# A change to a kernel

A Trainium2 kernel in raw Bass. Each change is traced through the code before it is run; then its result is given, and at the end why.

## The inputs

From the reference program:

~~~python
kernel_name = 'mk_decoder_postln_d1_seqx_r8_180b69'
~~~

The reference program's inputs, by name, type and shape:

~~~text
x: float32 [4, 256, 256]
ctx_2048: float32 [4, 256, 256]
L0_attn_W_K: float32 [16, 128, 256]
L0_attn_W_Q: float32 [16, 128, 256]
L0_attn_W_V: float32 [16, 128, 256]
L0_attn_W_O: float32 [256, 2048]
L0_xattn_q_w: float32 [256, 256]
L0_xattn_q_b: float32 [256]
L0_xattn_k_w: float32 [256, 256]
L0_xattn_k_b: float32 [256]
L0_xattn_v_w: float32 [256, 256]
L0_xattn_v_b: float32 [256]
L0_xattn_k_img_w: float32 [256, 256]
L0_xattn_k_img_b: float32 [256]
L0_xattn_v_img_w: float32 [256, 256]
L0_xattn_v_img_b: float32 [256]
L0_xattn_o_w: float32 [256, 256]
L0_xattn_o_b: float32 [256]
L0_xattn_norm_q_w: float32 [256]
L0_xattn_norm_k_w: float32 [256]
L0_xattn_norm_k_img_w: float32 [256]
L0_ffn_gate_w: float32 [256, 8]
L0_ffn_gate_b: float32 [8]
L0_ffn_w1: float32 [8, 256, 1024]
L0_ffn_b1: float32 [8, 1024]
L0_ffn_w2: float32 [8, 1024, 256]
L0_ffn_b2: float32 [8, 256]
~~~

## The kernel

This version passes the check below. Parts that the changes do not touch are left out, as marked.

~~~python
import concourse.bass as bass
from concourse import mybir
from contextlib import ExitStack
def build_decoder_layer(nc, xT_d, x_d, w_attn_d, ctxT_d, w_x_d, qb_d, kb_d, vb_d, ob_d, nq_d, nk_d,
                        gate_w_d, gate_b_d, w1_d, b1_d, w2_d, b2_d, xs_d, ys_d, out_d):
    f32 = mybir.dt.float32
    f32r = mybir.dt.float32r
    bf16 = mybir.dt.bfloat16
    u32 = mybir.dt.uint32
    i32 = mybir.dt.int32
    ALU = mybir.AluOpType
    ACT = mybir.ActivationFunctionType
    AX = mybir.AxisListType
    P = 128
    D = 256
    DC = D // P
    B = x_d.shape[1] // 2
    TT = x_d.shape[1]
    N = TT * P
    S = N // B
    PAIRS = w_attn_d.shape[0]
    H = 2 * PAIRS
    DH = P
    STEPS = H * B
    XH = 16
    XD = D // XH
    ITEMS = XH * B
    E = w1_d.shape[0]
    F = w1_d.shape[3]
    FC = F // P
    SCALE = float(DH) ** -0.5
    XSCALE = float(XD) ** -0.5
    MASKED = 1e10 * SCALE
    LN_EPS = 1e-5
    RMS_EPS = 1e-6
    PART = 512
    BIG = 3.0e38
    RSQRT_SEED = 1597463007.0
    AWAY = 4.0 * E * N
    CAP = N
    ctx = ExitStack()
    with ctx:
        def sem(name):
            return ctx.enter_context(nc.semaphore(name))
        def sb(stack, name, shape, dt=f32):
            return stack.enter_context(nc.sbuf_tensor(name, shape, dt))
# ... lines 47 to 49 left out
        mv = sb(ctx, "mv", [P, TT, 2])
        rstd = sb(ctx, "rstd", [P, TT])
        shift = sb(ctx, "shift", [P, TT])
        warm = sb(ctx, "warm", [P, 1])
        nt_a = sb(ctx, "nt_a", [P, TT])
        nt_b = sb(ctx, "nt_b", [P, TT])
        nt_c = sb(ctx, "nt_c", [P, TT])
        eps_ln = sb(ctx, "eps_ln", [P, 1])
        eps_rms = sb(ctx, "eps_rms", [P, 1])
        kss = sb(ctx, "kss", [P, TT])
        qss = sb(ctx, "qss", [P, TT])
        krs = sb(ctx, "krs", [P, TT])
        qrs = sb(ctx, "qrs", [P, TT])
        ctxT = sb(ctx, "ctxT", [P, DC, N])
        w_x = sb(ctx, "w_x", [P, 4, DC, D])
# ... lines 65 to 83 left out
        before = sb(ctx, "before", [P, P], bf16)
# ... lines 85 to 107 left out
        QT = [sb(s1, f"QT{i}", [P, N]) for i in range(2)]
        KT = [sb(s1, f"KT{i}", [P, N]) for i in range(2)]
        V = sb(s1, "V", [P, TT, 2 * DH])
        Sm = [sb(s1, f"Sm{i}", [P, 384]) for i in range(2)]
        Pr = [sb(s1, f"Pr{i}", [P, 384]) for i in range(2)]
        PT = [sb(s1, f"PT{i}", [P, 384]) for i in range(2)]
# ... lines 114 to 121 left out
        QA = [sb(s2, f"QA{i}", [P, XH // 2, S], f32r) for i in range(2)]
        QB = [sb(s2, f"QB{i}", [P, XH // 2, S], f32r) for i in range(2)]
# ... lines 124 to 131 left out
        XK = [XK0, XK1]
# ... lines 133 to 155 left out
        bank = [ctx.enter_context(nc.psum_tensor(f"bank{i}", [P, 512], f32)) for i in range(8)]
# ... lines 157 to 163 left out
        ps_xt = bank[6:8]
        names = """x_in0 x_in1 acc_in wqk_in0 wqk_in1 wv_in wo_in misc_in
            x0_written slots_zeroed
            zeroed ident_ready mask_ready x_split wqk_hi_ready wqk_split wv_hi_ready wv_split wo_hi_ready wo_split
            qk_done qk_evac v_done v_evac s_done s_masked exp_done rinv_ready p_norm pt_done pt_evac
            pv_done zhi_ready zlo_ready o_done o_added chain
            x1_ready xt_done xt_evac
            xk_done xv_done k_ready k_ss v_ready q_done q_ready q_ss
            pool_step krs_ready stats_ready rstd_ready weights_ready stack_ready stk_done stk_evac_act stk_evac_dve qzero_ready vzero_ready vd_ready
            xs_done xmax_ready xexp_done xrinv_ready xp_norm xpt_done xpt_evac xpv_done xz_evac
            xo_done xbias_ready xo_added
            x2_ready x2t_done x2t_evac g_in g_done sub_ready gexp_done sel_ready rank_done rank_read slots_ready cum_ready
            xs_written w_in0 w_in1 b2_in xg_in xgt_done xgt_ready h_done h_gelu h_hi_ready h_split w2_hi_ready w2_split y_done y_evac y_stored
            ylo_in yhi_in0 yhi_in1 yhi_in2 yhi_in3 yhi_in4 yhi_in5 yhi_in6 yhi_in7 var_ready root_ready factors_ready out_ready out_written""".split()
        s = {n: sem(n) for n in names}
        block = ctx.enter_context(nc.Block())
        def pairs_loop(eng, body):
            body(0, first_pair=True)
            with eng.Fori(1, PAIRS - 1) as p:
                body(p)
            body(PAIRS - 1, last_pair=True)
        ROUNDS = [(0, TT - 2), (TT - 2, TT)]
        H_PARTS = (0, 3, 6)
        NP = len(H_PARTS)
        STACK_AT = (6, 7, 8, 9, 11, 12, 13, 14)
# ... lines 189 to 200 left out
        def _(sp):
            half = N // 2
            sp.dma_start(xT_raw[:, :, 0:half], xT_d[:, :, 0:half]).then_inc(s["x_in0"], 16)
            sp.dma_start(w_raw[:, 0, :], w_attn_d[0, :, 0, :]).then_inc(s["wqk_in0"], 16)
            sp.dma_start(xT_raw[:, :, half:N], xT_d[:, :, half:N]).then_inc(s["x_in1"], 16)
            sp.dma_start(w_raw[:, 2, :], w_attn_d[0, :, 2, :]).then_inc(s["wv_in"], 16)
            sp.dma_start(w_raw[:, 1, :], w_attn_d[0, :, 1, :]).then_inc(s["wqk_in1"], 16)
# ... lines 208 to 214 left out
            sp.dma_start(w_raw[:, 1, :], w_attn_d[1, :, 1, :]).then_inc(s["wqk_in1"], 16)
            sp.dma_start(ctxT[:, :, :], ctxT_d).then_inc(s["misc_in"], 16)
            sp.dma_start(w_x[:, :, :, :], w_x_d).then_inc(s["misc_in"], 16)
            sp.dma_start(vb_col[:, :], vb_d).then_inc(s["misc_in"], 16)
            for n, row in enumerate((qb_d, kb_d, ob_d, nq_d, nk_d)):
                sp.dma_start(rows_bc[:, n, :], row.partition_broadcast(P)).then_inc(s["misc_in"], 16)
            sp.dma_start(gate_w[:, :, :], gate_w_d).then_inc(s["g_in"], 16)
            sp.dma_start(gate_b[:, :], gate_b_d.partition_broadcast(P)).then_inc(s["g_in"], 16)
# ... lines 223 to 270 left out
        def _(pool):
# ... lines 272 to 300 left out
            def split(part, hi, lo, hi_sem, hi_count, done):
                pool.nop(nofuse=True)
                g.tensor_copy(hi[:, :], w_raw[:, part, :]).then_inc(hi_sem, 1)
                pool.wait_ge(hi_sem, hi_count)
                g.tensor_tensor(lo[:, :], w_raw[:, part, :], hi[:, :].bitcast(f32), ALU.subtract).then_inc(done, 1)
            def split_wo(p, first_pair=False):
                pool.wait_ge(s["wo_in"], 16 * p + 16)
                if not first_pair:
                    pool.wait_ge(s["o_done"], TT * p)
                split(3, wo_hi, wo_lo, s["wo_hi_ready"], p + 1, s["wo_split"])
# ... lines 311 to 334 left out
            def stepped(ins):
                pool_steps[0] += 1
                ins.then_inc(s["pool_step"], 1)
                pool.wait_ge(s["pool_step"], pool_steps[0])
            def stack_make(u):
                b, k, j = u // 4, u // 2 % 2, u % 2
                t = 2 * b + j
                src, r = (k_tok, krs) if k == 0 else (q_tok, qrs)
                pool.wait_ge(s["krs_ready"], 1)
                if u >= 1:
                    pool.wait_ge(s["stack_ready"], u)
                stepped(g.tensor_scalar(kn[:, :], src[:, t, :], r[:, t:t + 1], None, ALU.mult))
                stepped(g.tensor_tensor(kn[:, :], kn[:, :], rows_bc[:, 4 - k, :], ALU.mult))
                if u >= 2:
                    pool.wait_ge(s["stk_done"], 2 * u - 2)
                hi, lo, whole = stack_parts(u, kn)
                stepped(g.tensor_copy(hi, whole))
                g.tensor_tensor(lo, whole, hi.bitcast(f32), ALU.subtract).then_inc(s["stack_ready"], 1)
            def rsqrt(dst, src, scale, eps, a, z):
                x, xh, y, t = nt_a[:, a:z], nt_c[:, a:z], dst[:, a:z], nt_b[:, a:z]
                stepped(g.tensor_scalar(x, src, scale, eps, ALU.mult, ALU.add))
                stepped(g.tensor_scalar(xh, x, -0.5, None, ALU.mult))
                stepped(g.tensor_scalar(y.bitcast(i32), x.bitcast(i32), -0.5, RSQRT_SEED, ALU.mult, ALU.add))
                for _ in range(3):
                    stepped(g.tensor_tensor(t, y, y, ALU.mult))
                    stepped(g.tensor_tensor(t, t, xh, ALU.mult))
                    stepped(g.tensor_scalar(t, t, 1.5, None, ALU.add))
                    stepped(g.tensor_tensor(y, y, t, ALU.mult))
            def q_scale(a, z):
                pool.wait_ge(s["q_ss"], z)
                rsqrt(qrs, qss[:, a:z], 1.0 / D, RMS_EPS, a, z)
                stepped(g.tensor_scalar(qrs[:, a:z], qrs[:, a:z], XSCALE, None, ALU.mult))
            stack_make(0)
            stack_make(1)
            pool.wait_ge(s["o_added"], STEPS)
            for i in range(2):
                g.memset(Vd[i][:, :, :, :], 0.0).then_inc(s["vzero_ready"], 1)
            pool.wait_ge(s["vzero_ready"], 2)
            def v_blocks(b):
                if b >= 2:
                    pool.wait_ge(s["xpv_done"], XH * (b - 1))
                pool.wait_ge(s["v_ready"], 2 * b + 2)
                for kc in range(2):
                    for u in range(2):
                        blocks = Vd[b % 2][:, kc, 8 * u:8 * u + 8, :].rearrange("p h n -> p (h n)")
                        diag = bass.AP(blocks.tensor, blocks.offset, [blocks.ap[0], [P + XD, 8], [1, XD]])
                        src = v_tok[:, 2 * b + kc, u * P:(u + 1) * P].rearrange("p (h d) -> p h d", h=8)
                        g.tensor_copy(diag, src).then_inc(s["vd_ready"], 1)
# ... lines 383 to 399 left out
            pool.wait_ge(s["stats_ready"], 1)
            rsqrt(rstd, mv[:, 0:TT - 2, 1], 1.0, LN_EPS, 0, TT - 2)
            pool.sem_inc(s["rstd_ready"], 1)
            pool.wait_ge(s["slots_zeroed"], 16 * (2 * E - 1))
# ... lines 404 to 431 left out
        def o_bank(p, t):
            return ps_v if isinstance(p, int) and p == PAIRS - 1 and t >= 3 and t % 2 == 1 else ps_o
        def stack_reads(n):
            batch, m = n // 8, n % 8
            return (6 * batch + (m // 2 + 1 if m < 4 else m - 1), 6 * batch + ((m + 1) // 2 if m < 4 else m - 1))
        @block.tensor
        def _(pe):
            mm = nc.tensor.matmul
            def three(out, lh, ll, rh, rl, start, stop):
                mm(out, lh, rh, start=start, stop=False)
                mm(out, lh, rl, start=False, stop=False)
                return mm(out, ll, rh, start=False, stop=stop)
# ... lines 444 to 475 left out
            def transposes(i, buf, fill=False):
                pe.wait_ge(s["p_norm"], i + 1)
                if not fill:
                    pe.wait_ge(s["pt_evac"], i)
                for k in range(3):
                    last = nc.tensor.transpose(ps_t[:, k * P:(k + 1) * P], Pr[buf][:, k * P:(k + 1) * P], ident[:, :])
                last.then_inc(s["pt_done"], 1)
            def pv(p, st, fill=False):
                hh, b = st // B, st % B
                i = 8 * p + st
                pe.wait_ge(s["v_evac"], TT * p + 2 * b + 2)
                pe.wait_ge(s["pt_evac"], i + 1)
                if not fill:
                    pe.wait_ge(s["zlo_ready"], i)
                mm(ps_z[:, 0:S], V[:, 2 * b, hh * DH:(hh + 1) * DH], PT[st % 2][:, 0:S], start=True, stop=False)
                mm(ps_z[:, P:S], V[:, 2 * b + 1, hh * DH:(hh + 1) * DH], PT[st % 2][:, S:S + P],
                   start=False, stop=True).then_inc(s["pv_done"], 1)
            def o_unit(p, t, fill=False):
                if t == 0:
                    pe.wait_ge(s["wo_split"], p + 1)
                pe.wait_ge(s["zlo_ready"], 8 * p + 5 + t // 2)
                ps = o_bank(p, t)
                if isinstance(p, int) and p == PAIRS - 1 and t >= 3:
                    pe.wait_ge(s["k_ready"], TT)
                    pe.wait_ge(s["o_added"], TT * p + t - 1)
                elif not fill:
                    pe.wait_ge(s["o_added"], TT * p + t)
                for hh in range(2):
                    last = three(ps[:, 0:D], z_hi[:, hh, t * P:(t + 1) * P], z_lo[:, hh, t * P:(t + 1) * P],
                                 wo_hi[:, hh * D:(hh + 1) * D], wo_lo[:, hh * D:(hh + 1) * D], hh == 0, hh == 1)
                last.then_inc(s["o_done"], 1)
            def xk_unit(t):
                pe.wait_ge(s["misc_in"], 16 * 8)
                pe.wait_ge(s["v_evac"], TT * PAIRS)
                if t >= 1:
                    pe.wait_ge(s["k_ready"], t)
                for c in range(DC):
                    last = mm(ps_v[:, 0:D], ctxT[:, c, t * P:(t + 1) * P], w_x[:, 1, c, :],
                              start=c == 0, stop=c == DC - 1)
                last.then_inc(s["xk_done"], 1)
            def xv_unit(t):
                pe.wait_ge(s["qk_evac"], 4 * H)
                if t >= 2:
                    pe.wait_ge(s["v_ready"], t - 1)
                for c in range(DC):
                    last = mm(ps_qk[t % 2][:, 0:D], ctxT[:, c, t * P:(t + 1) * P], w_x[:, 2, c, :],
                              start=c == 0, stop=c == DC - 1)
                last.then_inc(s["xv_done"], 1)
# ... lines 524 to 549 left out
                        v_unit(*v_tiles[1])
                    if last_pair and 2 <= st < 6:
                        xk_unit(2 * (st - 2) + 1)
                    if o_tiles:
                        o_unit(*o_tiles[1])
                    if started:
                        pv(prev_p, prev, fill=first_pair and st == 1)
            pe.wait_ge(s["x_split"], 2)
            for u in range(2):
                qk_unit(0, 0, u, fill=True)
            pe.wait_ge(s["x_split"], 4)
            for u in range(2, 4):
                qk_unit(0, 0, u)
            for t in range(4):
                v_unit(0, t, fill=True)
            pe.wait_ge(s["ident_ready"], 7)
            pairs_loop(pe, attend)
            transposes(STEPS - 1, 1)
            def stack_half(n):
                u, q = n // 2, n % 2
                pe.wait_ge(s["stack_ready"], u + 1)
                if n < 2:
                    pe.wait_ge(s["v_ready"], TT)
                else:
                    pe.wait_ge(s["stk_evac_act"], stack_reads(n - 2)[0])
                    if n > 2:
                        pe.wait_ge(s["stk_evac_dve"], stack_reads(n - 2)[1])
                for hp in range(4 * q, 4 * q + 4):
                    last = nc.tensor.transpose(ps_stack[q][:, (hp % 4) * P:(hp % 4 + 1) * P],
                                               stack[u % 2][:, 2 * hp:2 * hp + 2, :]
                                               .rearrange("p a n -> p (a n)").bitcast(f32), ident[:, :])
                last.then_inc(s["stk_done"], 1)
            def xt_unit(t):
                pe.wait_ge(s["x1_ready"], t + 1)
                if t >= 2:
                    pe.wait_ge(s["xt_evac"], t - 1)
                for c in range(DC):
                    last = nc.tensor.transpose(ps_s[t % 2][:, c * P:(c + 1) * P], acc[:, t, c * P:(c + 1) * P],
                                               ident[:, :])
                last.then_inc(s["xt_done"], 1)
            def q_unit(t):
                pe.wait_ge(s["xt_evac"], t + 1)
                ps = bank[4 + t % 2] if t < 4 else bank[5]
                if t == 2 or t == 3:
                    pe.wait_ge(s["q_ready"], t - 1)
                elif t >= 4:
                    pe.wait_ge(s["q_ready"], t)
                for c in range(DC):
                    last = mm(ps[:, 0:D], xT1[:, c, t * P:(t + 1) * P], w_x[:, 0, c, :],
                              start=c == 0, stop=c == DC - 1)
                last.then_inc(s["q_done"], 1)
            def x_scores(j):
                b, h = j // XH, j % XH
                if h == 0:
                    pe.wait_ge(s["stk_evac_act"], stack_reads(8 * b + 7)[0])
                    pe.wait_ge(s["stk_evac_dve"], stack_reads(8 * b + 7)[1])
                if j >= 2:
                    pe.wait_ge(s["xexp_done"], j - 1)
                q_ = (QA, QB)[h % 2][b % 2]
                for qt in range(2):
                    last = mm(ps_s[j % 2][:, qt * S:(qt + 1) * S], q_[:, h // 2, qt * P:(qt + 1) * P],
                              XK[b % 2][:, h // 2, :], start=True, stop=True)
                last.then_inc(s["xs_done"], 1)
            def x_transposes(j):
                pe.wait_ge(s["xp_norm"], j + 1)
                if j >= 2:
                    pe.wait_ge(s["xpt_evac"], j - 1)
                for kc in range(2):
                    for qt in range(2):
                        last = nc.tensor.transpose(ps_xt[j % 2][:, kc * S + qt * P:kc * S + (qt + 1) * P],
                                                   xP[j % 3][:, qt, kc * P:(kc + 1) * P], ident[:, :])
                last.then_inc(s["xpt_done"], 1)
            def x_pv(j):
                b, h = j // XH, j % XH
                g = j // 8
                if h == 0:
                    pe.wait_ge(s["vd_ready"], 4 * b + 4)
                pe.wait_ge(s["xpt_evac"], j + 1)
                if h % 8 == 0:
                    if g < 2:
                        pe.wait_ge(s["q_ready"], 4 if g == 0 else TT)
                    else:
                        pe.wait_ge(s["xz_evac"], g - 1)
                for kc in range(2):
                    last = mm(bank[4 + g % 2][:, 0:S], Vd[b % 2][:, kc, h, :], xPT[j % 2][:, kc, :],
                              start=h % 8 == 0 and kc == 0, stop=h % 8 == 7 and kc == 1)
                last.then_inc(s["xpv_done"], 1)
            def xo_unit(t):
                b = t // 2
                pe.wait_ge(s["xz_evac"], 2 * b + 2)
                pe.wait_ge(s["stk_evac_act"], stack_reads(8 * min(b + 1, B - 1) + 7)[0])
                pe.wait_ge(s["stk_evac_dve"], stack_reads(8 * min(b + 1, B - 1) + 7)[1])
                if b == B - 1:
                    pe.wait_ge(s["rank_read"], 1)
                for c in range(DC):
                    last = mm(ps_stack[t % 2][:, 0:D], xz[b % 2][:, c, (t % 2) * P:(t % 2 + 1) * P], w_x[:, 3, c, :],
                              start=c == 0, stop=c == DC - 1)
                last.then_inc(s["xo_done"], 1)
            def x2t_unit(v):
                pe.wait_ge(s["x2_ready"], 2 * v + 2)
                if v >= 2:
                    pe.wait_ge(s["x2t_evac"], v - 1)
                for t in (2 * v, 2 * v + 1):
                    for c in range(DC):
                        at = (t % 2 * DC + c) * P
                        last = nc.tensor.transpose(ps_stack[v % 2][:, at:at + P], acc[:, t, c * P:(c + 1) * P], ident[:, :])
                last.then_inc(s["x2t_done"], 1)
            def gate_unit(r):
                t0, t1 = ROUNDS[r]
                pe.wait_ge(s["x2t_evac"], t1 // 2)
                pe.wait_ge(s["g_in"], 16 * 3)
                for t in range(t0, t1):
                    for c in range(DC):
                        last = mm(ps_stack[0][:, t * E:(t + 1) * E], xT1[:, c, t * P:(t + 1) * P], gate_w[:, c, :],
                                  start=c == 0, stop=c == DC - 1)
                last.then_inc(s["g_done"], 1)
            def rank_unit(r):
                t0, t1 = ROUNDS[r]
                end = t1 + 1 if r else t1
                pe.wait_ge(s["sel_ready"], r + 1)
                out = ps_stack[1]
                out = out[:, 0:(TT + 1) * E].rearrange("p (t e) -> p t e", e=E)
                mm(out[:, t0:end, :], before[:, :], sel[:, t0:end, :],
                   start=True, stop=False)
                for t in range(end - 1):
                    a = max(t + 1, t0)
                    last = mm(out[:, a:end, :], ones_bf[:, :], sel[:, t:t + 1, :].to_broadcast([P, end - a, E]),
                              start=False, stop=t == end - 2)
                last.then_inc(s["rank_done"], 1)
            o_unit(PAIRS - 1, 2)
            pv(PAIRS - 1, 7)
            for t in range(3, TT):
                o_unit(PAIRS - 1, t)
            for n in range(4):
                stack_half(n)
            for t in range(TT):
                xt_unit(t)
                if 1 <= t < 5:
                    q_unit(t - 1)
            for n in range(4, 8):
                stack_half(n)
            for j in range(ITEMS):
                b, h = j // XH, j % XH
                x_scores(j)
                if j >= 2:
                    x_transposes(j - 2)
                if b == 0 and h in (0, 2, 4, 6):
                    q_unit(4 + h // 2)
                if b >= 1 and h == 4:
                    xo_unit(2 * b - 2)
                    xo_unit(2 * b - 1)
                if b + 1 < B and h in STACK_AT:
                    if h == STACK_AT[0] and b >= 1:
                        pe.wait_ge(s["xo_added"], 2 * b)
                    stack_half(8 * (b + 1) + STACK_AT.index(h))
                if b == B - 1:
                    if h == 9:
                        x2t_unit(0)
                    if h == 10:
                        x2t_unit(1)
                        x2t_unit(2)
                    if h == 12:
                        gate_unit(0)
                if j >= 3:
                    x_pv(j - 3)
            x_transposes(ITEMS - 2)
            x_pv(ITEMS - 3)
            x_transposes(ITEMS - 1)
            rank_unit(0)
            x_pv(ITEMS - 2)
            x_pv(ITEMS - 1)
            xo_unit(TT - 2)
            xo_unit(TT - 1)
            x2t_unit(TT // 2 - 1)
            gate_unit(1)
            rank_unit(1)
            pe.wait_ge(s["cum_ready"], 1)
            def xg_transposes(count_in):
                pe.wait_ge(s["xg_in"], count_in)
                for c in range(DC):
                    last = nc.tensor.transpose(bank[4][:, c * P:(c + 1) * P], xg[:, c * P:(c + 1) * P], ident[:, :])
                last.then_inc(s["xgt_done"], 1)
            xg_transposes(16)
            lo = 0
            for e in range(E):
                w1e = w1[e % 2]
                hi = pe.value_load(cum_i[0:1, e:e + 1], min_val=1, max_val=3 * E)
                pe.wait_ge(s[f"w_in{e % 2}"], 32 * (e // 2 + 1))
                with pe.Fori(lo, hi) as i:
                    pe.wait_ge(s["xgt_ready"], i + 1)
                    for f in range(FC):
                        pe.wait_ge(s["h_gelu"], i * FC + f + FC - 3)
                        for c in range(DC):
                            last = mm(bank[f % 4][:, 0:P], w1e[:, c, f * P:(f + 1) * P], xgT[:, c, :],
                                      start=c == 0, stop=c == DC - 1)
                        last.then_inc(s["h_done"], 1)
                    xg_transposes(i * 16 + 32)
# ... lines 747 to 756 left out
        def _(act):
            A = nc.scalar.activation
            def qk_evac(p, hh, u):
                act.wait_ge(s["qk_done"], 8 * p + 4 * hh + u + 1)
                dst = (QT if u % 2 == 0 else KT)[hh][:, u // 2 * 512:u // 2 * 512 + 512]
                A(dst, ps_qk[u % 2][:, :], ACT.Copy, scale=1.0 if u % 2 == 0 else -SCALE).then_inc(s["qk_evac"], 1)
            def v_evac(p, t):
                act.wait_ge(s["v_done"], TT * p + t + 1)
                A(V[:, t, :], ps_v[:, 0:D], ACT.Copy).then_inc(s["v_evac"], 1)
            def z_high(p, st):
                hh, b = st // B, st % B
                act.wait_ge(s["pv_done"], 8 * p + st + 1)
                A(z_hi[:, hh, b * S:(b + 1) * S], ps_z[:, 0:S], ACT.Copy).then_inc(s["zhi_ready"], 1)
            def exps(p, st, first_pair):
                buf = st % 2
                act.wait_ge(s["s_masked"], 8 * p + st + 1)
                if not (first_pair and st < 2):
                    act.wait_ge(s["pt_done"], 8 * p + st - 1)
                A(Pr[buf][:, 0:P], Sm[buf][:, 0:P], ACT.Exp, bias=nmax[buf][:, 0:1], scale=-1.0,
                  accum_out=rsum[buf][:, 0:1])
                A(Pr[buf][:, P:384], Sm[buf][:, P:384], ACT.Exp, bias=nmax[buf][:, 1:2], scale=-1.0,
                  accum_out=rsum[buf][:, 1:2]).then_inc(s["exp_done"], 1)
            def k_squares(t):
                act.wait_ge(s["k_ready"], t + 1)
                if t >= 1:
                    act.wait_ge(s["k_ss"], t)
                A(junk[:, :], k_tok[:, t, :], ACT.Square, accum_out=kss[:, t:t + 1]).then_inc(s["k_ss"], 1)
            def xv_evac(t):
                act.wait_ge(s["xv_done"], t + 1)
                A(v_tok[:, t, :], ps_qk[t % 2][:, 0:D], ACT.Copy).then_inc(s["v_ready"], 1)
# ... lines 787 to 812 left out
            z_high(PAIRS - 1, 6)
            def stack_read(n):
                b, k, j, q = n // 8, n // 4 % 2, n // 2 % 2, n % 2
                cols = slice(j * P, (j + 1) * P)
                if k == 0 and q == 1:
                    return
                act.wait_ge(s["stk_done"], n + 1)
                if n == 4:
                    act.wait_ge(s["qzero_ready"], 4)
                dst, rows = (XK, slice(0, P)) if k == 0 else (QA, slice(0, P // 2))
                A(dst[b % 2][rows, 4 * q:4 * q + 4, cols], ps_stack[q][rows, :].rearrange("p (a n) -> p a n", a=4),
                  ACT.Copy).then_inc(s["stk_evac_act"], 1)
            def q_squares(t):
                act.wait_ge(s["q_ready"], t + 1)
                if t >= 1:
                    act.wait_ge(s["q_ss"], t)
                else:
                    act.wait_ge(s["k_ss"], TT)
                A(junk[:, :], q_tok[:, t, :], ACT.Square, accum_out=qss[:, t:t + 1]).then_inc(s["q_ss"], 1)
            def xt_evac(t):
                act.wait_ge(s["xt_done"], t + 1)
                A(xT1[:, :, t * P:(t + 1) * P], ps_s[t % 2][:, 0:D].rearrange("p (c n) -> p c n", c=DC),
                  ACT.Copy).then_inc(s["xt_evac"], 1)
            def x_exps(j):
                act.wait_ge(s["xmax_ready"], j + 1)
                if j >= 3:
                    act.wait_ge(s["xpt_done"], j - 2)
                for qt in range(2):
                    last = A(xP[j % 3][:, qt, :], ps_s[j % 2][:, qt * S:(qt + 1) * S], ACT.Exp,
                             bias=xnmax[j % 3][:, qt:qt + 1], accum_out=xrsum[j % 3][:, qt:qt + 1])
                last.then_inc(s["xexp_done"], 1)
            def xpt_evac(j):
                act.wait_ge(s["xpt_done"], j + 1)
                if j >= 2:
                    act.wait_ge(s["xpv_done"], j - 1)
                A(xPT[j % 2][:, :, :], ps_xt[j % 2][:, :].rearrange("p (a n) -> p a n", a=2), ACT.Copy)\
                    .then_inc(s["xpt_evac"], 1)
            def xz_evac(g):
                b = g // 2
                act.wait_ge(s["xpv_done"], 8 * (g + 1))
                if b >= 2:
                    act.wait_ge(s["xo_done"], 2 * (b - 1))
                A(xz[b % 2][:, g % 2, :], bank[4 + g % 2][:, 0:S], ACT.Identity, bias=vb_col[:, g % 2:g % 2 + 1])\
                    .then_inc(s["xz_evac"], 1)
            def x2t_evac(v):
                act.wait_ge(s["x2t_done"], v + 1)
                A(xT1[:, :, 2 * v * P:(2 * v + 2) * P].rearrange("p c (t n) -> p t c n", t=2),
                  ps_stack[v % 2][:, :].rearrange("p (t c n) -> p t c n", t=2, c=DC), ACT.Copy).then_inc(s["x2t_evac"], 1)
            def gate_exp():
                act.wait_ge(s["sub_ready"], 1)
                A(probs[:, :, :], logits[:, :, :], ACT.Exp).then_inc(s["gexp_done"], 1)
            def norm_root(count, a, z):
                act.wait_ge(s["var_ready"], count)
                A(rstd[:, a:z], mv[:, a:z, 1], ACT.Sqrt, bias=eps_ln[:, 0:1]).then_inc(s["root_ready"], 1)
            z_high(PAIRS - 1, 7)
            act.wait_ge(s["k_ss"], TT)
            A(krs[:, :], kss[:, :], ACT.Sqrt, scale=1.0 / D, bias=eps_rms[:, 0:1]).then_inc(s["root_ready"], 1)
            stack_read(0)
            norm_root(1, 0, TT // 2)
            stack_read(2)
            norm_root(2, TT // 2, TT)
            act.wait_ge(s["misc_in"], 16 * 8)
            for t in range(TT):
                xt_evac(t)
                if t == 2:
                    q_squares(0)
                    q_squares(1)
                    act.wait_ge(s["q_ss"], 2)
                    A(qrs[:, 0:2], qss[:, 0:2], ACT.Sqrt, scale=1.0 / D, bias=eps_rms[:, 0:1])\
                        .then_inc(s["root_ready"], 1)
                    A(warm[:, :], eps_rms[:, :], ACT.Exp)
            for n in range(4, 8):
                stack_read(n)
            for j in range(ITEMS):
                b, h = j // XH, j % XH
                if j >= 2:
                    xpt_evac(j - 2)
                x_exps(j)
                if b == 0 and h in (1, 3, 5, 7):
                    if h == 1:
                        q_squares(2)
                        q_squares(3)
                    q_squares(4 + h // 2)
                if b + 1 < B and h - 1 in STACK_AT:
                    stack_read(8 * (b + 1) + STACK_AT.index(h - 1))
                if b == B - 1:
                    if h in (10, 11):
                        x2t_evac(h - 10)
                    if h == 11:
                        x2t_evac(2)
                if j >= 10 and (j - 3) % 8 == 7:
                    xz_evac((j - 10) // 8)
            xpt_evac(ITEMS - 2)
            xpt_evac(ITEMS - 1)
            xz_evac(2 * B - 1)
            norm_root(3, TT - 2, TT)
            x2t_evac(TT // 2 - 1)
            gate_exp()
            act.wait_ge(s["cum_ready"], 1)
            act.wait_ge(s["g_in"], 16 * 3)
            def w2_high(e):
                act.wait_ge(s[f"w_in{e % 2}"], 32 * (e // 2 + 1))
                for f in range(0, FC, 2):
                    last = A(w2_hi[e % 2][:, f:f + 2, :], w2[e % 2][:, f:f + 2, :], ACT.Copy)
                last.then_inc(s["w2_hi_ready"], 1)
            w2_high(0)
            lo = 0
            for e in range(E):
                hi = act.value_load(cum_i[0:1, e:e + 1], min_val=1, max_val=3 * E)
                if 1 <= e < E - 1:
                    act.wait_ge(s["y_done"], lo + 1)
                    d = s[f"w_in{(e + 1) % 2}"]
                    act.dma_start(w1[(e + 1) % 2][:, :, :], w1_d[e + 1]).then_inc(d, 16)
                    act.dma_start(w2[(e + 1) % 2][:, :, :], w2_d[e + 1]).then_inc(d, 16)
                with act.Fori(lo, hi) as i:
                    for f in range(FC):
                        act.wait_ge(s["h_done"], i * FC + f + 1)
                        if f in H_PARTS:
                            act.wait_ge(s["h_split"], i * NP + 1 + H_PARTS.index(f))
                        A(hT[:, f, :], bank[f % 4][:, 0:P], ACT.Gelu_apprx_tanh, bias=b1[:, e, f:f + 1])\
                            .then_inc(s["h_gelu"], 1)
                if e + 1 < E:
                    w2_high(e + 1)
                lo = hi
            for g in range(TT // 2):
                norm_root(4 + g, 2 * g, 2 * g + 2)
                act.wait_ge(s["factors_ready"], g + 1)
                for t in (2 * g, 2 * g + 1):
                    A(acc[:, t, :], acc[:, t, :], ACT.Identity, scale=rstd[:, t:t + 1], bias=shift[:, t:t + 1])\
                        .then_inc(s["out_ready"], 1)
        @block.vector
        def _(dve):
            v = nc.vector
            chain_count = [0]
            def chained(ins):
                chain_count[0] += 1
                ins.then_inc(s["chain"], 1)
                dve.wait_ge(s["chain"], chain_count[0])
            def inverse(dst, count):
                dve.wait_ge(s["root_ready"], count)
                return v.reciprocal(dst, dst)
            def split_x(half):
                cols = slice(half * 512, (half + 1) * 512)
                dve.wait_ge(s[f"x_in{half}"], 16)
                for c in range(DC):
                    chained(v.tensor_copy(xT_hi[:, c, cols], xT_raw[:, c, cols]))
                    v.tensor_tensor(xT_lo[:, c, cols], xT_raw[:, c, cols], xT_hi[:, c, cols].bitcast(f32),
                                    ALU.subtract).then_inc(s["x_split"], 1)
            def split_w(part, hi, lo, done):
                chained(v.tensor_copy(hi[:, :], w_raw[:, part, :]))
                v.tensor_tensor(lo[:, :], w_raw[:, part, :], hi[:, :].bitcast(f32), ALU.subtract).then_inc(done, 1)
            def mask_max(p, st, first_pair):
                buf = st % 2
                dve.wait_ge(s["s_done"], 8 * p + st + 1)
                if not (first_pair and st < 2):
                    dve.wait_ge(s["exp_done"], 8 * p + st - 1)
                dve.nop(nofuse=True)
                for a, z in ((0, P), (P, 384)):
                    last = v.tensor_tensor_reduce(out=Sm[buf][:, a:z], in0=ps_s[buf][:, a:z], in1=mask[:, a:z],
                                                  scale=1.0, scalar=BIG, op0=ALU.add, op1=ALU.min,
                                                  accum_out=nmax[buf][:, (a > 0):(a > 0) + 1])
                last.then_inc(s["s_masked"], 1)
            def pt_evac(i, buf, fill=False):
                dve.wait_ge(s["pt_done"], i + 1)
                if not fill:
                    dve.wait_ge(s["pv_done"], i - 1)
                v.tensor_copy(PT[buf][:, :], ps_t[:, 0:384]).then_inc(s["pt_evac"], 1)
            def o_add(p, t, start=False):
                m = TT * p + t
                dve.wait_ge(s["o_done"], m + 1)
                if not start:
                    dve.wait_ge(s["o_added"], m)
                v.tensor_tensor(acc[:, t, :], acc[:, t, :], o_bank(p, t)[:, 0:D], ALU.add).then_inc(s["o_added"], 1)
            def z_low(p, st):
                hh, b = st // B, st % B
                dve.wait_ge(s["zhi_ready"], 8 * p + st + 1)
                cols = slice(b * S, (b + 1) * S)
                v.tensor_tensor(z_lo[:, hh, cols], ps_z[:, 0:S], z_hi[:, hh, cols].bitcast(f32), ALU.subtract)\
                    .then_inc(s["zlo_ready"], 1)
            def normalise(i, buf):
                dve.wait_ge(s["exp_done"], i + 1)
                v.reciprocal(rinv[buf][:, :], rsum[buf][:, :]).then_inc(s["rinv_ready"], 1)
                dve.wait_ge(s["rinv_ready"], i + 1)
                v.tensor_scalar(Pr[buf][:, 0:P], Pr[buf][:, 0:P], rinv[buf][:, 0:1], None, ALU.mult)
                v.tensor_scalar(Pr[buf][:, P:384], Pr[buf][:, P:384], rinv[buf][:, 1:2], None, ALU.mult)\
                    .then_inc(s["p_norm"], 1)
            def k_add(t):
                dve.wait_ge(s["xk_done"], t + 1)
                if t == 0:
                    dve.wait_ge(s["misc_in"], 16 * 8)
                v.tensor_tensor(k_tok[:, t, :], ps_v[:, 0:D], rows_bc[:, 1, :], ALU.add).then_inc(s["k_ready"], 1)
            def soften(p, first_pair=False, last_pair=False):
# ... lines 1005 to 1023 left out
            v.memset(eps_ln[:, :], LN_EPS)
            v.memset(eps_rms[:, :], RMS_EPS)
            split_x(0)
            dve.wait_ge(s["wqk_in0"], 16)
# ... lines 1028 to 1036 left out
            def stack_make(u):
                t = u % 2
                dve.wait_ge(s["stack_ready"], u)
                chained(v.scalar_tensor_tensor(out=qn[:, :], in0=q_tok[:, t, :], scalar=qrs[:, t:t + 1],
                                               in1=rows_bc[:, 3, :], op0=ALU.mult, op1=ALU.mult))
                dve.wait_ge(s["stk_done"], 2 * u - 2)
                hi, lo, whole = stack_parts(u, qn)
                chained(v.tensor_copy(hi, whole))
                v.tensor_tensor(lo, whole, hi.bitcast(f32), ALU.subtract).then_inc(s["stack_ready"], 1)
            def stack_read(n):
                b, k, j, q = n // 8, n // 4 % 2, n // 2 % 2, n % 2
                cols = slice(j * P, (j + 1) * P)
                if k == 0 and q == 0:
                    return
                dve.wait_ge(s["stk_done"], n + 1)
                if n == 4:
                    dve.wait_ge(s["qzero_ready"], 4)
                dst, rows = (XK, slice(0, P)) if k == 0 else (QB, slice(P // 2, P))
                v.tensor_copy(dst[b % 2][rows, 4 * q:4 * q + 4, cols],
                              ps_stack[q][rows, :].rearrange("p (a n) -> p a n", a=4)).then_inc(s["stk_evac_dve"], 1)
            def row_stats(t):
                chained(v.bn_stats(stats[:, t, :], acc[:, t, :]))
                return v.bn_aggr(mv[:, t, :], stats[:, t, :])
            def norm_apply(t, ready):
                v.tensor_scalar(acc[:, t, :], acc[:, t, :], mv[:, t, 0:1], rstd[:, t:t + 1],
                                ALU.subtract, ALU.mult).then_inc(ready, 1)
            def q_add(t):
                dve.wait_ge(s["q_done"], t + 1)
                ps = bank[4 + t % 2] if t < 4 else bank[5]
                v.tensor_tensor(q_tok[:, t, :], ps[:, 0:D], rows_bc[:, 0, :], ALU.add).then_inc(s["q_ready"], 1)
            def x_max(j):
                dve.wait_ge(s["xs_done"], j + 1)
                v.tensor_reduce(xnmax[j % 3][:, :], ps_s[j % 2][:, :].rearrange("p (a n) -> p a n", a=2), AX.X,
                                ALU.max, negate=True).then_inc(s["xmax_ready"], 1)
            def x_normalise(j):
                dve.wait_ge(s["xexp_done"], j + 1)
                v.reciprocal(xrinv[j % 3][:, :], xrsum[j % 3][:, :]).then_inc(s["xrinv_ready"], 1)
                dve.wait_ge(s["xrinv_ready"], j + 1)
                for qt in range(2):
                    last = v.tensor_scalar(xP[j % 3][:, qt, :], xP[j % 3][:, qt, :], xrinv[j % 3][:, qt:qt + 1], None,
                                           ALU.mult)
                last.then_inc(s["xp_norm"], 1)
            def xo_add(t, stats_sem="chain"):
                dve.wait_ge(s["xo_done"], t + 1)
                dve.wait_ge(s["xbias_ready"], TT)
                v.tensor_tensor(acc[:, t, :], acc[:, t, :], ps_stack[t % 2][:, 0:D], ALU.add).then_inc(s["xo_added"], 1)
                dve.wait_ge(s["xo_added"], t + 1)
                if stats_sem == "chain":
                    chained(row_stats(t))
                else:
                    row_stats(t).then_inc(s[stats_sem], 1)
            def over_experts(a, t0, t1):
                return a.unsqueeze(2).to_broadcast([P, t1 - t0, E])
            def gate_logits(r):
                t0, t1 = ROUNDS[r]
                n = t1 - t0
                dve.wait_ge(s["g_done"], r + 1)
                chained(v.tensor_tensor(logits[:, t0:t1, :], ps_stack[0][:, t0 * E:t1 * E].rearrange("p (t e) -> p t e", t=n),
                                        gate_b[:, :].unsqueeze(1).to_broadcast([P, n, E]), ALU.add))
                for t in range(t0, t1):
                    last = v.max(top[:, t, :], logits[:, t, :])
                chained(last)
            def gate_index(r):
                t0, t1 = ROUNDS[r]
                for t in range(t0, t1):
                    last = v.max_index(top_i[:, t, :], top[:, t, :], logits[:, t, :])
                chained(last)
            def gate_select(r):
                t0, t1 = ROUNDS[r]
                n = t1 - t0
                chained(v.tensor_copy(top_f[:, t0:t1, :], top_i[:, t0:t1, 0:2]))
                for k, oneh in enumerate((first, second)):
                    last = v.tensor_tensor(oneh[:, t0:t1, :], iota_e[:, :].unsqueeze(1).to_broadcast([P, n, E]),
                                           over_experts(top_f[:, t0:t1, k], t0, t1), ALU.is_equal)
                chained(last)
                v.tensor_tensor(sel[:, t0:t1, :], first[:, t0:t1, :], second[:, t0:t1, :], ALU.add)\
                    .then_inc(s["sel_ready"], 1)
            def over_all(a):
                return a.unsqueeze(2).to_broadcast([P, TT, E])
            def gate_shift():
                v.tensor_tensor(logits[:, :, :], logits[:, :, :], over_all(top[:, :, 0]), ALU.subtract)\
                    .then_inc(s["sub_ready"], 1)
            def gate_weights():
                dve.wait_ge(s["gexp_done"], 1)
                chained(v.tensor_reduce(w12[:, :], probs[:, :, :], AX.X, ALU.add))
                chained(v.reciprocal(w12[:, :], w12[:, :]))
                chained(v.tensor_tensor(probs[:, :, :], probs[:, :, :], over_all(w12[:, :]), ALU.mult))
                chained(v.tensor_tensor(comb[:, :, :], probs[:, :, :], sel[:, 0:TT, :], ALU.mult))
                chained(v.tensor_reduce(w12[:, :], comb[:, :, :], AX.X, ALU.add))
                chained(v.reciprocal(w12[:, :], w12[:, :]))
                chained(v.tensor_tensor(comb[:, :, :], comb[:, :, :], over_all(w12[:, :]), ALU.mult))
            def slots(r):
                t0, t1 = ROUNDS[r]
                n = t1 - t0
                sl, st, st_hi = slot[:, t0:t1, :], slot_t[:, t0:t1, :], slot_u[:, t0:t1, :]
                dve.wait_ge(s["rank_done"], r + 1)
                last = v.tensor_tensor(sl, ps_stack[1][:, t0 * E:t1 * E].rearrange("p (t e) -> p t e", t=n),
                                       iota_slot[:, :].unsqueeze(1).to_broadcast([P, n, E]), ALU.add)
                if r == 0:
                    last.then_inc(s["rank_read"], 1)
                    dve.wait_ge(s["rank_read"], 1)
                else:
                    chained(last)
                v.scalar_tensor_tensor(out=st, in0=sel[:, t0:t1, :], scalar=-AWAY, in1=sl, op0=ALU.mult, op1=ALU.add)
                chained(v.scalar_tensor_tensor(out=st_hi, in0=sel[:, t0:t1, :], scalar=AWAY, in1=sl, op0=ALU.mult,
                                               op1=ALU.add))
                v.tensor_reduce(slot_lh[:, t0:t1, 0], st, AX.X, ALU.min)
                chained(v.tensor_reduce(slot_lh[:, t0:t1, 1], st_hi, AX.X, ALU.max))
                v.tensor_scalar(slot_lh[:, t0:t1, 0], slot_lh[:, t0:t1, 0], AWAY, None, ALU.add)
                chained(v.tensor_scalar(slot_lh[:, t0:t1, 1], slot_lh[:, t0:t1, 1], -AWAY, None, ALU.add))
                v.tensor_copy(slot_i[:, t0:t1, :], slot_lh[:, t0:t1, :]).then_inc(s["slots_ready"], 1)
            def count_tiles():
                chained(v.tensor_scalar(tiles_i[:, :], ps_stack[1][:, TT * E:(TT + 1) * E], P / 2 - 0.5, 1.0 / P,
                                        ALU.add, ALU.mult))
                chained(v.tensor_scalar(tiles_f[:, :], tiles_i[:, :], 1.0, None, ALU.max))
                chained(v.tensor_tensor_scan(cum_f[:, :], tiles_f[:, :], zeros_e[:, :], 0.0, ALU.add, ALU.add))
                v.tensor_copy(cum_i[:, :], cum_f[:, :]).then_inc(s["cum_ready"], 1)
            def slot_weights():
                for k in range(2):
                    chained(v.tensor_tensor(slot_t[:, :, :], slot[:, :, :], over_all(slot_lh[:, :, k]), ALU.is_equal))
                    chained(v.tensor_tensor(slot_t[:, :, :], slot_t[:, :, :], comb[:, :, :], ALU.mult))
                    chained(v.tensor_reduce(w_lh[:, :, k], slot_t[:, :, :], AX.X, ALU.add))
            def norm_half(g):
                half = range(g * TT // 2, (g + 1) * TT // 2)
                for t in half:
                    last = v.bn_stats(stats[:, t, :], acc[:, t, :])
                chained(last)
                for t in half:
                    last = v.bn_aggr(mv[:, t, :], stats[:, t, :])
                last.then_inc(s["var_ready"], 1)
                chained(inverse(rstd[:, half.start:half.stop], 2 + g))
                for t in half:
                    norm_apply(t, s["x1_ready"])
            o_add(PAIRS - 1, 1)
            pt_evac(STEPS - 1, 1)
            z_low(PAIRS - 1, 6)
            o_add(PAIRS - 1, 2)
            z_low(PAIRS - 1, 7)
            for t in range(3, TT):
                o_add(PAIRS - 1, t)
                if t == 3:
                    inverse(krs[:, :], 1).then_inc(s["krs_ready"], 1)
            stack_read(1)
            dve.wait_ge(s["o_added"], STEPS)
            norm_half(0)
            stack_read(3)
            norm_half(1)
            q_add(0)
            q_add(1)
            chained(inverse(qrs[:, 0:2], 4))
            chained(v.tensor_scalar(qrs[:, 0:2], qrs[:, 0:2], XSCALE, None, ALU.mult))
            stack_make(2)
            stack_make(3)
            q_add(2)
            q_add(3)
            for n in range(4, 8):
                stack_read(n)
            for j in range(ITEMS):
                b, h = j // XH, j % XH
                x_max(j)
                if j >= 1:
                    x_normalise(j - 1)
                if b == 0 and h in (1, 3, 5, 7):
                    q_add(4 + h // 2)
                if b + 1 < B and h - 1 in STACK_AT:
                    stack_read(8 * (b + 1) + STACK_AT.index(h - 1))
                if b >= 1 and h == 5:
                    xo_add(2 * b - 2)
                    xo_add(2 * b - 1)
                if b == B - 1:
                    if h == 6:
                        dve.sem_inc(s["stats_ready"], 1)
                    if h in (8, 9):
                        dve.wait_ge(s["rstd_ready"], 1)
                        for t in range(3 * (h - 8), 3 * (h - 7)):
                            norm_apply(t, s["x2_ready"])
                    if h == 13:
                        gate_logits(0)
                    if h == 14:
                        gate_index(0)
                    if h == 15:
                        gate_select(0)
            x_normalise(ITEMS - 1)
            slots(0)
            xo_add(TT - 2)
            xo_add(TT - 1, stats_sem="var_ready")
            chained(inverse(rstd[:, TT - 2:TT], 5))
            norm_apply(TT - 2, s["x2_ready"])
            norm_apply(TT - 1, s["x2_ready"])
            gate_logits(1)
            gate_index(1)
            gate_select(1)
            slots(1)
            count_tiles()
            gate_shift()
            def xgt_evac(count_done):
                dve.wait_ge(s["xgt_done"], count_done)
                v.tensor_copy(xgT[:, :, :], bank[4][:, 0:D].rearrange("p (c n) -> p c n", c=DC))\
                    .then_inc(s["xgt_ready"], 1)
            def w2_low(e):
                dve.wait_ge(s["w2_hi_ready"], e + 1)
                for f in range(0, FC, 2):
                    last = v.tensor_tensor(w2_lo[:, f:f + 2, :], w2[e % 2][:, f:f + 2, :],
                                           w2_hi[e % 2][:, f:f + 2, :].bitcast(f32), ALU.subtract)
                last.then_inc(s["w2_split"], 1)
            gate_weights()
            slot_weights()
            dve.wait_ge(s["b2_in"], 16)
# ... lines 1245 to 1269 left out
            def factors(g):
                two = slice(2 * g, 2 * g + 2)
                chained(inverse(rstd[:, two], 6 + g))
                v.scalar_tensor_tensor(out=shift[:, two], in0=mv[:, two, 0], scalar=-1.0, in1=rstd[:, two],
                                       op0=ALU.mult, op1=ALU.mult).then_inc(s["factors_ready"], 1)
            for g in range(TT // 2):
# ... lines 1276 to 1290 left out
def kernel(**inputs):
# ... lines 1292 to 1295 left out
    P = 128
    def chunks(a):
        n = a.shape[-2] // P
        b = a.reshape(*a.shape[:-2], n, P, a.shape[-1])
        return np.moveaxis(b, -3, -2)
# ... lines 1301 to 1303 left out
    def per_head(w):
        t = chunks(np.swapaxes(w, 1, 2))
        t = t.reshape(pairs, 2, *t.shape[1:])
        return np.moveaxis(t, 1, 2).reshape(pairs, P, 2, -1)
# ... lines 1308 to 1327 left out
    for name, a in laid.items():
        a = np.ascontiguousarray(a)
        arrays["in_" + name] = a
        args.append(nc.dram_tensor("in_" + name, a.shape, mybir.dt.from_np(a.dtype), kind="ExternalInput").ap())
    tiles = x.shape[0] // P
    slots = g["L0_ffn_w1"].shape[0] * x.shape[0]
    args.append(nc.dram_tensor("x_slots", (slots, x.shape[1]), mybir.dt.float32, kind="Internal").ap())
    args.append(nc.dram_tensor("y_slots", (slots, x.shape[1]), mybir.dt.float32, kind="Internal").ap())
    out = nc.dram_tensor("out", (P, tiles, x.shape[1]), mybir.dt.float32, kind="ExternalOutput").ap()
# ... lines 1337 to 1341 left out
~~~

## The check

Each version is built for the chip and then run in the instruction-level simulator with its race detector on. The run must end, and the outputs must be finite and agree with the reference within bounds. A version can fail by a data race, a semaphore race, a deadlock, NaN or inf, wrong values, a read of memory that it has not written, or a refusal by the build. The simulator fills memory that was never written with NaN and refuses most reads of bytes that still belong to an earlier tile.

## Change 1, to the kernel above

~~~diff
--- before.py
+++ after.py
@@ -680,14 +680,20 @@
             pv(PAIRS - 1, 7)
             for t in range(3, TT):
                 o_unit(PAIRS - 1, t)
-            for n in range(4):
+            for t in range(2):
+                xt_unit(t)
+            q_unit(0)
+            xt_unit(2)
+            q_unit(1)
+            xt_unit(3)
+            stack_half(0)
+            stack_half(1)
+            q_unit(2)
+            q_unit(3)
+            for n in range(2, 8):
                 stack_half(n)
-            for t in range(TT):
+            for t in range(4, TT):
                 xt_unit(t)
-                if 1 <= t < 5:
-                    q_unit(t - 1)
-            for n in range(4, 8):
-                stack_half(n)
             for j in range(ITEMS):
                 b, h = j // XH, j % XH
                 x_scores(j)
@@ -867,22 +873,22 @@
             z_high(PAIRS - 1, 7)
             act.wait_ge(s["k_ss"], TT)
             A(krs[:, :], kss[:, :], ACT.Sqrt, scale=1.0 / D, bias=eps_rms[:, 0:1]).then_inc(s["root_ready"], 1)
+            norm_root(1, 0, TT // 2)
+            act.wait_ge(s["misc_in"], 16 * 8)
+            for t in range(4):
+                xt_evac(t)
             stack_read(0)
-            norm_root(1, 0, TT // 2)
+            q_squares(0)
+            q_squares(1)
             stack_read(2)
+            act.wait_ge(s["q_ss"], 2)
+            A(qrs[:, 0:2], qss[:, 0:2], ACT.Sqrt, scale=1.0 / D, bias=eps_rms[:, 0:1]).then_inc(s["root_ready"], 1)
             norm_root(2, TT // 2, TT)
-            act.wait_ge(s["misc_in"], 16 * 8)
-            for t in range(TT):
-                xt_evac(t)
-                if t == 2:
-                    q_squares(0)
-                    q_squares(1)
-                    act.wait_ge(s["q_ss"], 2)
-                    A(qrs[:, 0:2], qss[:, 0:2], ACT.Sqrt, scale=1.0 / D, bias=eps_rms[:, 0:1])\
-                        .then_inc(s["root_ready"], 1)
-                    A(warm[:, :], eps_rms[:, :], ACT.Exp)
+            A(warm[:, :], eps_rms[:, :], ACT.Exp)
             for n in range(4, 8):
                 stack_read(n)
+            for t in range(4, TT):
+                xt_evac(t)
             for j in range(ITEMS):
                 b, h = j // XH, j % XH
                 if j >= 2:
@@ -1156,7 +1162,7 @@
                     chained(v.tensor_tensor(slot_t[:, :, :], slot[:, :, :], over_all(slot_lh[:, :, k]), ALU.is_equal))
                     chained(v.tensor_tensor(slot_t[:, :, :], slot_t[:, :, :], comb[:, :, :], ALU.mult))
                     chained(v.tensor_reduce(w_lh[:, :, k], slot_t[:, :, :], AX.X, ALU.add))
-            def norm_half(g):
+            def norm_stats(g):
                 half = range(g * TT // 2, (g + 1) * TT // 2)
                 for t in half:
                     last = v.bn_stats(stats[:, t, :], acc[:, t, :])
@@ -1164,7 +1170,9 @@
                 for t in half:
                     last = v.bn_aggr(mv[:, t, :], stats[:, t, :])
                 last.then_inc(s["var_ready"], 1)
-                chained(inverse(rstd[:, half.start:half.stop], 2 + g))
+            def norm_half(g, count):
+                half = range(g * TT // 2, (g + 1) * TT // 2)
+                chained(inverse(rstd[:, half.start:half.stop], count))
                 for t in half:
                     norm_apply(t, s["x1_ready"])
             o_add(PAIRS - 1, 1)
@@ -1176,15 +1184,17 @@
                 o_add(PAIRS - 1, t)
                 if t == 3:
                     inverse(krs[:, :], 1).then_inc(s["krs_ready"], 1)
+            dve.wait_ge(s["o_added"], STEPS)
+            norm_stats(0)
+            norm_half(0, 2)
             stack_read(1)
-            dve.wait_ge(s["o_added"], STEPS)
-            norm_half(0)
-            stack_read(3)
-            norm_half(1)
             q_add(0)
             q_add(1)
-            chained(inverse(qrs[:, 0:2], 4))
+            norm_stats(1)
+            chained(inverse(qrs[:, 0:2], 3))
             chained(v.tensor_scalar(qrs[:, 0:2], qrs[:, 0:2], XSCALE, None, ALU.mult))
+            norm_half(1, 4)
+            stack_read(3)
             stack_make(2)
             stack_make(3)
             q_add(2)
~~~

### Trace

1. The diff, hunk by hunk.
 - PE: `xt_unit(0..3)` and `q_unit(0..3)` now surround `stack_half(0)` and `stack_half(1)`. Then come `stack_half(2..7)`, then `xt_unit(4..7)`, then the item loop. Touches `ps_s`, `ps_stack`, `bank[4]`, `bank[5]`.
 - ACT: `norm_root(1, ...)` and `xt_evac(0..3)` move before `stack_read(0)`. The `qrs` root is taken before `norm_root(2, ...)`. `xt_evac(4..7)` now follow `stack_read(4..7)`. Touches `root_ready`, `xt_evac`, `stk_evac_act`, `xT1`.
 - DVE: `norm_half` is divided into `norm_stats(g)` and `norm_half(g, count)`.
 - DVE: the sequence is reordered, with root counts 2, 3 and 4.

2. Sizes. `i = 8 * p + st` with `hh, b = st // B, st % B` and two heads gives B = 4. So TT = 8, STEPS is 8 per pair and ITEMS = 64. `stack_reads` yields n=0: (1,0), 1: (1,1), 2: (2,1), 3: (2,2), 4: (3,3), 5: (4,4), 7: (6,6).

3. Do the `root_ready` counts match? ACT produces krs = 1, rstd[0:4] = 2, qrs = 3, rstd[4:8] = 4. DVE consumes `inverse(krs, 1)`, `norm_half(0, 2)`, `inverse(qrs[:, 0:2], 3)`, `norm_half(1, 4)`. Every number meets its own producer. The later `norm_root(3, ...)` is increment 5, consumed by `inverse(..., 5)`. `var_ready` reaches 1 in `norm_stats(0)` and 2 in `norm_stats(1)`, matching the ACT waits.

4. Is there a cycle at the front?
 - DVE runs `norm_stats(0)`. ACT roots it, DVE brings `x1_ready` to 4, and PE runs xt 0 and 1.
 - `q_unit(0)` needs `xt_evac` 1, xt 2 needs 1, `q_unit(1)` needs 2, and xt 3 needs 2. ACT runs the four evacuations without other waits in between.
 - `stack_half(0)` and `stack_half(1)` need `stack_ready` 1 from Pool, which follows `krs_ready`. DVE `stack_read(1)` needs `stk_done` 2, then `q_add(0)` and `q_add(1)` bring `q_ready` to 2.
 - `q_unit(2)` and `q_unit(3)` need `q_ready` 1 and 2. They are met.

5. Is there a cycle in the middle?
 - `stack_half(2)` needs `stack_ready` 2 and `stk_evac_act` 1, from ACT `stack_read(0)`. It gives `stk_done` 3, which releases ACT `stack_read(2)`. The q root follows, then `norm_root(2)` with `var_ready` 2, which DVE gave before waiting on root 3.
 - `stack_half(3)` needs (1,1), and DVE `stack_read(1)` has run.
 - DVE `stack_read(3)` needs `stk_done` 4. `stack_make(2)` needs `stk_done` 2 and `stack_make(3)` needs 4.
 - `stack_half(4)` needs `stack_ready` 3 and (2,1). `stack_half(5)` needs (2,2).
 - `stack_half(6)` needs `stack_ready` 4 and (3,3), where DVE reaches `stack_read(4)` after `q_add(2)` and `q_add(3)`, whose matmuls are already issued. `stack_half(7)` needs (4,4).
 The printed waits form no cycle. The producer of `qzero_ready` and `stack_parts` are in lines left out, and the changed lines leave them alone.

6. Are the early writes to `bank[4]`, `bank[5]` and `xT1` safe against stage one? The bank aliases are left out. Every printed DVE reader of a stage-one bank (`mask_max`, `o_add`, `z_low`, `pt_evac`, `k_add`) precedes `norm_half(0, 2)`, hence `x1_ready`. The ACT reader `z_high(PAIRS - 1, 7)` precedes `xt_evac(0)`. `q_unit(0)` waits for `xt_evac` 1, which follows both. The Trainium skill's page on TensorE says ACT and DVE queues are strict FIFO, so those reads come first. `xT1` is first written after `xt_unit(0)`, behind all stage-one matmuls.

7. Does moving q units disturb q data? `q_unit(2)` reuses `bank[4]` after `q_ready` 1, so `q_add(0)` has read it. `q_unit(3)` reuses `bank[5]` after `q_ready` 2. `q_squares(0)` and `q_squares(1)` wait for `q_ready` 1 and 2, the first also for `k_ss` and the second for `q_ss` 1, so `junk` stays ordered too.

8. Are xt units 4 to 7 ordered with their evacuations? `if t >= 2: pe.wait_ge(s["xt_evac"], t - 1)` gives waits 3, 4, 5, 6. `xt_unit(6)` overwrites `ps_s[0]` after `xt_evac(4)`, and `xt_unit(7)` overwrites `ps_s[1]` after `xt_evac(5)`. ACT performs these evacuations after `stack_read(7)`. PE reaches `xt_unit(4)` with `stk_evac_act` at 4, so there is no cycle.

9. What protects `ps_s` at the handover to the item loop? PE goes straight from `xt_unit(7)` to `x_scores(0)`, which writes `ps_s[0]`. Its waits are `stk_evac_act` 6 and `stk_evac_dve` 6. The guard `if j >= 2` leaves out `xexp_done` for j = 0 and 1.
 - Before the change, ACT ran `xt_evac(0..7)` ahead of `stack_read(4..7)`. A `stk_evac_act` of 6 therefore implied `xt_evac(6)` and `xt_evac(7)` had finished.
 - After it, the sixth `stk_evac_act` comes from `stack_read(7)`, which precedes `xt_evac(4)`. It implies nothing about the last evacuations.
 - The strongest `xt_evac` wait PE has met is the 6 in `xt_unit(7)`, covering t = 0 to 5. `xt_evac(6)` reads `ps_s[0][:, 0:D]` and raises the seventh.

10. Does another path close it? The DVE count of 6 comes from `stack_read(7)`, which waits only for `stk_done` 8. `x1_ready` comes from DVE and says nothing about ACT's reads in `xt_evac(6)` and `xt_evac(7)`. `q_unit(4)` waits for `xt_evac` 5 and stands after `x_scores(0)`. `x_scores(1)` writes `ps_s[1]` with no wait of its own, against `xt_evac(7)`. `x_scores(2)` waits for `xexp_done` 1, which is too late. Both pairs stay unordered.

11. How do the two meet in time? When `xt_evac` becomes 6, PE is released for `xt_unit(7)` while ACT begins `xt_evac(6)`. Two transposes later PE starts the score matmuls in `ps_s[0]`, with both stack counts already at 6. The Trainium skill's PSUM page says a TensorE write and a ScalarE read on one bank and quadrant at once raise a collision error. If the scores landed first, `xT1` would take score values for tile 6.

12. Weighing. The counts of `root_ready`, `var_ready`, `stack_ready` and `stk_done` agree, and no printed wait closes a cycle. The semaphores keep one ordered chain of increments. The fault met first is `x_scores(0)` writing `ps_s[0]` unordered with `xt_evac(6)`, followed by `x_scores(1)` against `xt_evac(7)`. The missing order exists on every schedule, and wrong values would only be its consequence. The forecast is a data race on PSUM.

Verdict before the run: it fails with a data race (chance of passing: 3 in 100).

### Result

The version failed with a data race.

~~~text
PsumBankConflict: PSUM bank conflict (core 0): Activation READ(bank2) and the earlier PE WRITE(bank2) both use PSUM bank 2, partitions 0-31, and nothing orders them: the earlier instruction is PE instruction #1690 and engine Activation is only synchronized with PE instructions through #1686.
Prior Instruction I-2258 :  PE Matmult out=[dt.float32@bank2_set+256:[[512, 128], [1, 256]]] in=[dt.float32r@XK0_set:[[2048, 128], [1, 256]], dt.float32r@QA0_set+128:[[2048, 128], [1, 128]]] start_tensor_calc=True stop_tensor_calc=True tile_size=(128, 128) tile_position=(0, 0)  update:S[xs_done]++1
Current Instruction I-4546 : ACT Activation wait:S[xt_done]>=7 out=[dt.float32@xT1_set+768:[[2048, 128], [1024, 2], [1, 128]]] in=[dt.float32@bank2_set:[[512, 128], [1, 256]], 0, 1, 0] func=ActivationFunctionType.Copy  update:S[xt_evac]++1
~~~

## Trying a fix

Steps 9 to 11 found this fault: PE #1690 is the second matmul of `x_scores(0)`, in bank2; the Activation waiting for `xt_done` 7 is `xt_evac(6)`, synchronized through #1686 only. `x_scores(0)` and `x_scores(1)` need `xt_evac` counts 7 and 8.

~~~diff
--- before.py
+++ after.py
@@ -606,4 +606,6 @@
                 if j >= 2:
                     pe.wait_ge(s["xexp_done"], j - 1)
+                else:
+                    pe.wait_ge(s["xt_evac"], TT - 1 + j)
                 q_ = (QA, QB)[h % 2][b % 2]
                 for qt in range(2):
~~~

The new waits are 7 for `ps_s[0]` and 8 for `ps_s[1]`, so each first score write follows the last evacuation of its bank. Both transpose units are already issued and ACT reaches `x_exps(0)` only after `xt_evac(7)`, so no cycle appears. All `xt_evac` increments come from ACT in order, so a later one does not race with a wait. The remaining risk is a second fault in the reordered section or in aliases left out; the printed counts make it small. Chance of passing: 92 in 100.

The patched version passed the check.

The patched version passed, so both waits order the scores in the simulator without a deadlock; it was not run on a chip. The patch cures the fault and keeps the whole reordering. Each wait covers one bank, so `x_scores(0)` may still overlap `xt_evac(7)`. PE meets its waits in program order, so `q_unit(4)`, which stands behind `x_scores(0)` and writes `bank[5]`, now also comes after `xt_evac(6)`. The run did not test either wait alone, so the need for the second rests on the code.

## Why change 1 failed

The deciding rule, from the message and the Trainium skill's PSUM page, is that two engines on one bank and quadrant must be ordered. In the passing kernel ACT finished all eight `xt_evac` before `stack_read(4)`, so PE's wait for `stk_evac_act` 6 protected both first score units. That page reports `PSUM_COLLISION` and wrong read data when such accesses overlap, so a chip would be exposed to harm too (not run).

The trace in hindsight. Step 9 decided it, and step 10 closed the other paths.

Step 11 goes further than the code shows in "with both stack counts already at 6". `xt_evac` 6 implies only `stk_evac_act` 6. The DVE count is raised separately and may lag, which changes the timing but not the missing order.

The second pair, `x_scores(1)` against `xt_evac(7)`, is not named by the message. The printed waits leave it unordered in the failing version, and the patched version orders it by awaiting `xt_evac` 8.

The pass, with all other lines the same, supports the no-deadlock and count findings of steps 3 to 8 in the simulator. Steps 5 and 6 left `stack_parts`, the `qzero_ready` producer and the bank aliases open.

To carry over. When evacuations of a shared PSUM bank are moved behind other work on ACT, check whether the bank's next writer relied on a different semaphore that used to come after them. Look especially at the first trips, where a guard such as `if j >= 2` omits the reuse wait.
